# A change to a kernel

A Trainium2 kernel in Tile for eight cores. Each change is traced through the code before it is run; then its result is given, and at the end why.

## The inputs

From the reference program:

~~~python
kernel_name = 'mk_prb_d1_jaxref_r4_bb6ff9'
~~~

The reference program's inputs, by name, type and shape, before any split over the cores:

~~~text
L0_attn_x: bfloat16 [8, 512, 256]
L0_attn_Wq: bfloat16 [256, 256]
L0_attn_bq: bfloat16 [256]
L0_attn_Wk: bfloat16 [256, 256]
L0_attn_bk: bfloat16 [256]
L0_attn_Wv: bfloat16 [256, 256]
L0_attn_bv: bfloat16 [256]
L0_attn_Wo: bfloat16 [256, 256]
L0_attn_bo: bfloat16 [256]
L0_attn_Aq: bfloat16 [8, 256]
L0_attn_Bq: bfloat16 [256, 8]
L0_attn_Av: bfloat16 [8, 256]
L0_attn_Bv: bfloat16 [256, 8]
L0_ffn_router_w: bfloat16 [256, 8]
L0_ffn_router_b: bfloat16 [8]
L0_ffn_we_gate: bfloat16 [8, 256, 256]
L0_ffn_we_up: bfloat16 [8, 256, 256]
L0_ffn_we_down: bfloat16 [8, 256, 256]
~~~

## The kernel

This version passes the check below.

~~~python
import contextlib
import concourse.bass as bass
import concourse.tile as tile
from concourse import mybir
from concourse.libnrt import PhysicalAddress
from concourse.masks import make_identity
from concourse.replica_groups import get_dma_mask_from_physical
from concourse.libnrt import logical_to_physical_core_id
BF16 = mybir.dt.bfloat16
F32 = mybir.dt.float32
AF = mybir.ActivationFunctionType
OP = mybir.AluOpType
AX = mybir.AxisListType
H, D, C, T, E = 16, 16, 256, 512, 8
NQ = 4
P = 128
NB = 16
LIMIT = 256.0 * 256.0
ET = mybir.EngineType
DELAY = 4
def input_shard_spec():
    return {"L0_attn_x": (("core_a", "core_b", "hbm"), None, None)}
def kernel(tc, ins, outs):
    nc = tc.nc
    out = outs[0]
    x_d = ins["L0_attn_x"]
    G = lambda n: ins["L0_attn_" + n]
    Fm = lambda n: ins["L0_ffn_" + n]
    with (
        tc.sbuf_pool(name="const", bufs=1) as cp,
        tc.sbuf_pool(name="work", bufs=3) as wp,
        tc.sbuf_pool(name="pp", bufs=6) as ppool,
        tc.sbuf_pool(name="aa", bufs=2 * (DELAY + 2)) as ap_,
        tc.psum_pool(name="ps_s", bufs=2) as ps_s,
        tc.psum_pool(name="ps_o", bufs=1) as ps_o,
        tc.psum_pool(name="ps_g", bufs=2) as ps_g,
        tc.psum_pool(name="ps_y", bufs=1) as ps_y,
        tc.manual_schedule(),
        contextlib.ExitStack() as stack,
    ):
        warm = cp.tile([P, P], BF16, name="warm")
        nc.vector.memset(warm[:], 0.0)
        A = cp.tile([P, 2, C], BF16, name="A_qv")
        Bl = cp.tile([P, 2, 2, P], BF16, name="B_qv")
        nc.vector.memset(Bl[:], 0.0)
        nc.vector.memset(A[:], 0.0)
        eps_t = cp.tile([P, 1], F32, name="eps_t")
        nc.vector.memset(eps_t[:], 1e-5)
        ones_b = cp.tile([P, P], BF16, name="ones_b")
        nc.vector.memset(ones_b[:], 1.0)
        x_sb = cp.tile([P, NQ, C], BF16, name="x_sb")
        xr = x_d[0].rearrange("(c p) f -> p c f", p=P)
        nc.sync.dma_start(out=x_sb[:, 0:2], in_=xr[:, 0:2])
        nc.scalar.dma_start(out=x_sb[:, 2:4], in_=xr[:, 2:4])
        def loadw(name, eng):
            t = cp.tile([P, 2, C], BF16, name="w_" + name)
            eng.dma_start(out=t[:], in_=G(name).rearrange("(k p) f -> p k f", p=P))
            return t
        Wk = loadw("Wk", nc.sync)
        nc.sync.dma_start(out=Bl[:, 0, :, 0:8], in_=G("Bq").rearrange("(k p) r -> p k r", p=P))
        nc.sync.dma_start(out=Bl[:, 1, :, 0:8], in_=G("Bv").rearrange("(k p) r -> p k r", p=P))
        Wq = loadw("Wq", nc.sync)
        rw = cp.tile([P, 2, E], BF16, name="rw")
        nc.sync.dma_start(out=rw[:], in_=Fm("router_w").rearrange("(k p) e -> p k e", p=P))
        nc.scalar.dma_start(out=A[0:8, 0], in_=G("Aq")[:, :])
        nc.scalar.preload_act_table_set("sqrt_and_others")
        ident = cp.tile([P, P], BF16, name="ident")
        make_identity(nc, ident[:])
        bqk = cp.tile([P, 2, 2], BF16, name="bqk")
        nc.gpsimd.dma_start(out=bqk[:, 1], in_=G("bk").rearrange("(k p) -> p k", p=P))
        nc.gpsimd.dma_start(out=bqk[:, 0], in_=G("bq").rearrange("(k p) -> p k", p=P))
        nc.sync.dma_start(out=A[0:8, 1], in_=G("Av")[:, :])
        Wv = loadw("Wv", nc.sync)
        bvb = cp.tile([P, C], BF16, name="bvb")
        bob = cp.tile([P, C], BF16, name="bob")
        rbb = cp.tile([P, E], BF16, name="rbb")
        nc.sync.dma_start(out=bvb[:], in_=G("bv")[None, :].to_broadcast([P, C]))
        nc.sync.dma_start(out=rbb[:], in_=Fm("router_b")[None, :].to_broadcast([P, E]))
        wg = cp.tile([P, E, 2, C], BF16, name="wg")
        wu = cp.tile([P, E, 2, C], BF16, name="wu")
        wd = cp.tile([P, E, 2, C], BF16, name="wd")
        def loade(t, n, lo, hi):
            nc.sync.dma_start(out=t[:, lo:hi], in_=Fm(n)[lo:hi].rearrange("e (k p) f -> p e k f", p=P))
        loade(wg, "we_gate", 0, 2)
        loade(wu, "we_up", 0, 2)
        Wo = loadw("Wo", nc.sync)
        nc.sync.dma_start(out=bob[:], in_=G("bo")[None, :].to_broadcast([P, C]))
        loade(wg, "we_gate", 2, 4)
        loade(wu, "we_up", 2, 4)
        loade(wd, "we_down", 0, 2)
        for lo in (4, 6):
            loade(wg, "we_gate", lo, lo + 2)
            loade(wu, "we_up", lo, lo + 2)
            loade(wd, "we_down", lo - 2, lo)
        loade(wd, "we_down", 6, 8)
        pari = cp.tile([P, 8], F32, name="pari")
        nc.gpsimd.memset(pari[:], 1.0)
        nc.gpsimd.affine_select(
            out=pari[:], in_=pari[:], compare_op=OP.is_ge, fill=0.0, base=0,
            pattern=[[-16, 8]], channel_multiplier=1,
        )
        nc.gpsimd.affine_select(
            out=pari[:], in_=pari[:], compare_op=OP.is_ge, fill=0.0, base=15,
            pattern=[[16, 8]], channel_multiplier=-1,
        )
        par = cp.tile([P, 2], F32, name="par")
        for j in range(2):
            nc.gpsimd.tensor_tensor(out=par[:, j : j + 1], in0=pari[:, j : j + 1], in1=pari[:, j + 2 : j + 3], op=OP.add)
            nc.gpsimd.tensor_tensor(out=par[:, j : j + 1], in0=par[:, j : j + 1], in1=pari[:, j + 4 : j + 5], op=OP.add)
            nc.gpsimd.tensor_tensor(out=par[:, j : j + 1], in0=par[:, j : j + 1], in1=pari[:, j + 6 : j + 7], op=OP.add)
        hmask = cp.tile([P, 8], BF16, name="hmask")
        nc.gpsimd.tensor_copy(out=hmask[:], in_=pari[:])
        def keep_warm(n):
            for _ in range(n):
                nc.tensor.matmul(ob[:, 0:P], lhsT=warm[:], rhs=warm[:], start=True, stop=True)
        ob = ps_o.tile([P, 512], F32, name="ob")
        yb = ps_y.tile([P, 2, C], F32, name="yb")
        for _ in range(18):
            nc.tensor.matmul(ob[:, 0:P], lhsT=warm[:], rhs=warm[:], start=True, stop=True)
        mv = cp.tile([P, NQ, 2], F32, name="mv")
        rstd = cp.tile([P, NQ], F32, name="rstd")
        xn = cp.tile([P, NQ, C], BF16, name="xn")
        bqkf = cp.tile([P, 2, 2], F32, name="bqkf")
        bkm = cp.tile([P, 2, 2], F32, name="bkm")
        WkT = cp.tile([P, 2, C], BF16, name="WkT")
        WqT = cp.tile([P, 2, C], BF16, name="WqT")
        WvT = cp.tile([P, 2, C], BF16, name="WvT")
        WoT = cp.tile([P, 2, C], BF16, name="WoT")
        BT = cp.tile([P, 2, C], BF16, name="BT")
        xT = cp.tile([P, 2, T], BF16, name="xT")
        xnT = cp.tile([P, 2, T], BF16, name="xnT")
        def stats(cs):
            sts = []
            for c in cs:
                st = wp.tile([P, 6], F32, name="st")
                nc.vector.bn_stats(out=st[:], in_=x_sb[:, c])
                sts.append(st)
            for c, st in zip(cs, sts):
                nc.vector.bn_aggr(out=mv[:, c], in_=st[:])
        def wT(w, lora, pt):
            for kc in range(2):
                for kd in range(2):
                    o = pt[:, kc, kd * P : (kd + 1) * P]
                    nc.tensor.matmul(o, lhsT=w[:, kd, kc * P : (kc + 1) * P], rhs=ident[:], start=True, stop=lora is None)
                    if lora is not None:
                        nc.tensor.matmul(o, lhsT=A[:, lora, kc * P : (kc + 1) * P], rhs=BT[:, lora, kd * P : (kd + 1) * P], start=False, stop=True)
        def transposes(pt, src, cs):
            for i, c in enumerate(cs):
                for k in range(2):
                    nc.tensor.transpose(pt[:, k, i], src[:, c, k * P : (k + 1) * P], ident[:])
        flat = lambda t: t[:].rearrange("p k c t -> p k (c t)")
        half = lambda t, h: t[:, :, h * 2 * P : (h + 1) * 2 * P]
        def norm(eng, c):
            eng.tensor_scalar(
                out=xn[:, c], in0=x_sb[:, c], scalar1=mv[:, c, 0:1], scalar2=rstd[:, c : c + 1],
                op0=OP.subtract, op1=OP.mult,
            )
        stats((0, 1))
        stats((2, 3))
        pr0 = ps_g.tile([P, 2, 2, P], BF16, name="pr0", tag="g")
        transposes(pr0, x_sb, (0, 1))
        nc.scalar.copy(out=half(xT, 0), in_=flat(pr0))
        pr1 = ps_g.tile([P, 2, 2, P], BF16, name="pr1", tag="g")
        transposes(pr1, x_sb, (2, 3))
        nc.scalar.copy(out=half(xT, 1), in_=flat(pr1))
        hw = ps_s.tile([P, 2, C], F32, name="hw", tag="S")
        wT(Wk, None, hw)
        nc.scalar.copy(out=WkT[:], in_=hw[:])
        ptb = ps_g.tile([P, C], F32, name="ptb", tag="g")
        for k in range(2):
            nc.tensor.matmul(ptb[:, k * P : (k + 1) * P], lhsT=Bl[:, 0, k], rhs=ident[:], start=True, stop=True)
        nc.vector.tensor_scalar(out=BT[:, 0], in0=ptb[:], scalar1=4.0, scalar2=None, op0=OP.mult)
        nc.scalar.activation(out=rstd[:], in_=mv[:, :, 1], func=AF.Sqrt, bias=eps_t[:])
        nc.scalar.preload_act_table_set("exp_and_others")
        keep_warm(3)
        hw2 = ps_s.tile([P, 2, C], F32, name="hw2", tag="S")
        wT(Wq, 0, hw2)
        nc.scalar.copy(out=WqT[:], in_=hw2[:])
        pr = ps_g.tile([P, NQ + 1, E], F32, name="pr", tag="g")
        for c in range(NQ):
            for kc in range(2):
                nc.tensor.matmul(pr[:, c], lhsT=xT[:, kc, c * P : (c + 1) * P], rhs=rw[:, kc], start=kc == 0, stop=kc == 1)
        for kc in range(2):
            nc.tensor.matmul(pr[:, NQ], lhsT=ones_b[:], rhs=rw[:, kc], start=kc == 0, stop=kc == 1)
        keep_warm(2)
        nc.vector.reciprocal(out=rstd[:], in_=rstd[:])
        nc.gpsimd.tensor_copy(out=bqkf[:], in_=bqk[:])
        for j in range(2):
            nc.gpsimd.tensor_scalar(out=bkm[:, j], in0=bqkf[:, 1], scalar1=par[:, j : j + 1], scalar2=None, op0=OP.mult)
        for c in range(NQ):
            norm(nc.vector, c)
        px = ps_s.tile([P, 2, 2, P], BF16, name="px", tag="S")
        transposes(px, xn, (0, 1))
        nc.vector.tensor_copy(out=half(xnT, 0), in_=flat(px))
        px2 = ps_g.tile([P, 2, 2, P], BF16, name="px2", tag="g")
        transposes(px2, xn, (2, 3))
        keep_warm(6)
        nc.vector.tensor_copy(out=half(xnT, 1), in_=flat(px2))
        rs = cp.tile([P, NQ + 1, E], F32, name="rs")
        nc.vector.tensor_copy(out=rs[:], in_=pr[:])
        bc = lambda ap: ap.to_broadcast([P, NQ, E])
        tmp = cp.tile([P, NQ, E], F32, name="tmp")
        lg = cp.tile([P, NQ, E], F32, name="lg")
        nc.gpsimd.tensor_tensor(out=tmp[:], in0=rs[:, NQ : NQ + 1].to_broadcast([P, NQ, E]), in1=bc(mv[:, :, 0:1]), op=OP.mult)
        nc.gpsimd.tensor_tensor(out=lg[:], in0=rs[:, 0:NQ], in1=tmp[:], op=OP.subtract)
        nc.gpsimd.tensor_tensor(out=lg[:], in0=lg[:], in1=bc(rstd[:, :, None]), op=OP.mult)
        nc.gpsimd.tensor_tensor(out=lg[:], in0=lg[:], in1=rbb[:, None, :].to_broadcast([P, NQ, E]), op=OP.add)
        qT = cp.tile([P, 2, T], BF16, name="qT")
        kM = cp.tile([P, 2, 2, T], BF16, name="kM")
        def proj(o, w, g, h, sl=None):
            sl = sl or slice(h * 2 * P, (h + 1) * 2 * P)
            for kc in range(2):
                nc.tensor.matmul(o[:, sl], lhsT=w[:, kc, g * P : (g + 1) * P], rhs=xnT[:, kc, sl], start=kc == 0, stop=kc == 1)
        def k_act(o, j, g, sl=slice(0, T)):
            nc.scalar.activation(out=kM[:, j, g, sl], in_=o[:, sl], func=AF.Identity, bias=bkm[:, j, g : g + 1], scale=par[:, j : j + 1])
        def k_dve(o, j, g, sl=slice(0, T)):
            nc.vector.tensor_scalar(out=kM[:, j, g, sl], in0=o[:, sl], scalar1=bqkf[:, 1, g : g + 1], scalar2=par[:, j : j + 1], op0=OP.add, op1=OP.mult)
        def q_ev(eng, o, g, sl=slice(0, T)):
            if eng is nc.scalar:
                nc.scalar.activation(out=qT[:, g, sl], in_=o[:, sl], func=AF.Identity, bias=bqkf[:, 0, g : g + 1])
            else:
                nc.vector.tensor_scalar(out=qT[:, g, sl], in0=o[:, sl], scalar1=bqkf[:, 0, g : g + 1], scalar2=None, op0=OP.add)
        pq0 = ps_s.tile([P, P], F32, name="pq0", tag="S")
        yf = yb[:].rearrange("p a c -> p (a c)")
        proj(ob, WkT, 0, 0)
        proj(pq0, WqT, 0, 0, slice(0, P))
        proj(yf, WkT, 0, 1)
        k_act(ob, 0, 0, slice(0, 2 * P))
        k_dve(yf, 0, 0, slice(2 * P, T))
        q_ev(nc.scalar, pq0, 0, slice(0, P))
        ptiles = {}
        po_t = {}
        gu_t = {}
        a3_t = {}
        y_t = {}
        wb = cp.tile([P, NQ, E, P], BF16, name="wb")
        xb = cp.tile([P, NQ, C], F32, name="xb")
        res = cp.tile([P, NQ, C], BF16, name="res")
        def S(b):
            q, g, p = b // 4, (b % 4) // 2, b % 2
            sa = ps_s.tile([P, 2, 4, P], F32, name="sa", tag="S")
            sb = ps_s.tile([P, 2, 4, P], F32, name="sb", tag="S")
            for kc in range(4):
                for r in range(4):
                    nc.tensor.matmul(
                        (sa, sb)[r // 2][:, r % 2, kc], lhsT=kM[32 * r : 32 * r + 32, p, g, kc * P : (kc + 1) * P],
                        rhs=qT[32 * r : 32 * r + 32, g, q * P : (q + 1) * P], start=True, stop=True,
                    )
            return sa, sb
        def EXP(b, st):
            ps = []
            for s in st:
                pt = ppool.tile([P, 2, 4, P], BF16, name="pexp")
                nc.scalar.activation(out=pt[:], in_=s[:], func=AF.Exp, scale=0.25)
                ps.append(pt)
            ptiles[b] = ps
        def AV(b):
            q, g, p = b // 4, (b % 4) // 2, b % 2
            if b % 4 == 0:
                po_t[q] = ob[:, 0 : H * (D + 1)].rearrange("p (h d) -> p h d", d=D + 1)
            po = po_t[q]
            ps = ptiles.pop(b)
            for r in range(4):
                h = g * 8 + 2 * r + p
                for kc in range(4):
                    nc.tensor.matmul(po[:, h], lhsT=ps[r // 2][:, r % 2, kc], rhs=v1[:, kc, h], start=kc == 0, stop=kc == 3)
        def pair(b, only):
            return [2 * (b % 4) + i for i in range(2) if only is None or i == only]
        def GU(b, only=None):
            q = b // 4
            for e in pair(b, only):
                gu = ps_g.tile([P, 2, 2, P], F32, name="gu", tag="g")
                for a, w in ((0, wg), (1, wu)):
                    for f in range(2):
                        for kc in range(2):
                            nc.tensor.matmul(gu[:, a, f], lhsT=w[:, e, kc, f * P : (f + 1) * P], rhs=xnT[:, kc, q * P : (q + 1) * P], start=kc == 0, stop=kc == 1)
                gu_t[q, e] = gu
        th_t = {}
        def TH(b, only=None):
            q = b // 4
            for e in pair(b, only):
                th = wp.tile([P, 2, P], BF16, name="th")
                nc.scalar.activation(out=th[:], in_=gu_t[q, e][:, 0], func=AF.Tanh, scale=0.5)
                th_t[q, e] = th
        def AA(b, only=None):
            q = b // 4
            for e in pair(b, only):
                gu, th = gu_t.pop((q, e)), th_t.pop((q, e))
                a1 = wp.tile([P, 2, P], BF16, name="a1")
                nc.vector.scalar_tensor_tensor(out=a1[:], in0=th[:], scalar=1.0, in1=gu[:, 0], op0=OP.add, op1=OP.mult)
                a2 = ap_.tile([P, 2, P], BF16, name="a2")
                nc.vector.tensor_tensor(out=a2[:], in0=a1[:], in1=gu[:, 1], op=OP.mult)
                a3_t[q, e] = a2
        def EW(b, only=None):
            TH(b, only)
            AA(b, only)
        def WT(b, only=None, eng=nc.gpsimd):
            q = b // 4
            for e in pair(b, only):
                a2 = a3_t[q, e]
                a3 = ap_.tile([P, 2, P], BF16, name="a3")
                eng.tensor_tensor(out=a3[:], in0=a2[:], in1=wb[:, q, e, None, :].to_broadcast([P, 2, P]), op=OP.mult)
                a3_t[q, e] = a3
        def DN(b, only=None):
            q = b // 4
            if b % 4 == 0:
                y_t[q] = yb[:, q % 2]
            for e in pair(b, only):
                a3 = a3_t.pop((q, e))
                for f in range(2):
                    nc.tensor.matmul(y_t[q], lhsT=a3[:, f], rhs=wd[:, e, f], start=e == 0 and f == 0, stop=e == E - 1 and f == 1)
        on_t = {}
        def NORM(q):
            po = po_t[q]
            rc = wp.tile([P, H], F32, name="rc")
            nc.vector.reciprocal(out=rc[:], in_=po[:, :, D])
            on = wp.tile([P, C], BF16, name="on")
            nc.vector.tensor_tensor(
                out=on[:].rearrange("p (h d) -> p h d", d=D), in0=po[:, :, 0:D],
                in1=rc[:, :, None].to_broadcast([P, H, D]), op=OP.mult,
            )
            on_t[q] = on
        def OTR(q, ev=nc.vector.tensor_copy):
            pot = ob[:, 384:512].bitcast(BF16).rearrange("p (k t) -> p k t", k=2)
            for k in range(2):
                nc.tensor.transpose(pot[:, k], on_t[q][:, k * P : (k + 1) * P], ident[:])
            oT = wp.tile([P, 2, P], BF16, name="oT")
            ev(out=oT[:], in_=pot)
            on_t[q] = oT
        def OPROJ(q):
            oT = on_t.pop(q)
            for k in range(2):
                nc.tensor.matmul(y_t[q], lhsT=oT[:, k], rhs=WoT[:, k], start=False, stop=False)
        def RES(q):
            nc.vector.tensor_tensor(out=res[:, q], in0=y_t[q], in1=xb[:, q], op=OP.add)
        lands = [cp.tile([P, 8, C], BF16, name=f"land{q}") for q in range(NQ)]
        groups = [list(range(8))]
        cc = stack.enter_context(tc.collective(replica_groups=groups, shared_outs=[l[:] for l in lands], sems=NQ))
        def SEND(q):
            land = lands[q]
            recv = cc.sems[q]
            for arm in tc.SwitchCoreId([mybir.EngineType.Pool, mybir.EngineType.SP], n=128):
                rank = arm.logical % 8
                me = arm.pa
                root = PhysicalAddress.from_phys(
                    logical_to_physical_core_id(arm.logical - rank, arm.node_id_4), node_id=arm.node_id_4
                )
                if rank == 0:
                    if q == 0:
                        cc.wait_entry_barrier(synchronizes=[l[:] for l in lands])
                    n = sum(
                        bin(get_dma_mask_from_physical(logical_to_physical_core_id(arm.logical + r, arm.node_id_4), me.phys)).count("1")
                        for r in range(1, 8)
                    )
                    cc.wait_inc(recv, n, acquire=[land[:]])
                    nc.sync.dma_start(out=out[0, q * P : (q + 1) * P], in_=res[:, q])
                    nc.sync.dma_start(out=out[1:8, q * P : (q + 1) * P].rearrange("b p f -> p b f"), in_=land[:, 1:8])
                else:
                    cc.remote_dma(
                        land[:, rank], res[:, q], remote_sem=recv, pid=root.pnc, routing_id=root.rid,
                        dma_engine_mask=get_dma_mask_from_physical(me.phys, root.phys),
                    )
        sqq = cp.tile([P, 2, T], BF16, name="sqq")
        sqk = cp.tile([P, 2, 2, T], BF16, name="sqk")
        m1 = cp.tile([P, 2], BF16, name="m1")
        m2 = cp.tile([1, 2], F32, name="m2")
        flag = cp.tile([1, 1], mybir.dt.int32, name="flag")
        nrm = ob[:, 272:400].rearrange("p (a c g h) -> p a c g h", a=2, c=4, g=2)
        def SQK(g):
            nc.gpsimd.tensor_tensor(out=sqk[:, :, g], in0=kM[:, :, g], in1=kM[:, :, g], op=OP.mult)
        def SQQ():
            nc.vector.tensor_tensor(out=sqq[:], in0=qT[:], in1=qT[:], op=OP.mult)
        def NRMK():
            for g in range(2):
                for c in range(NQ):
                    for j in range(2):
                        nc.tensor.matmul(nrm[:, 1, c, g], lhsT=sqk[:, j, g, c * P : (c + 1) * P], rhs=hmask[:], start=j == 0, stop=j == 1)
        def NRMQ():
            for g in range(2):
                for c in range(NQ):
                    nc.tensor.matmul(nrm[:, 0, c, g], lhsT=sqq[:, g, c * P : (c + 1) * P], rhs=hmask[:], start=True, stop=True)
        def FLAG1():
            nc.vector.tensor_reduce(out=m1[:], in_=ob[:, 272:400].rearrange("p (a n) -> p a n", a=2), op=OP.max, axis=AX.X)
        mT = ob[0:1, 272:400].bitcast(BF16).rearrange("p (a n) -> p a n", a=2)
        def FLAG2():
            for j in range(2):
                nc.tensor.transpose(mT[:, j], m1[:, j : j + 1], ident[:])
        def FLAG3():
            nc.vector.tensor_reduce(out=m2[:], in_=mT, op=OP.max, axis=AX.X)
            nc.vector.tensor_scalar(out=flag[:], in0=m2[:, 0:1], scalar1=m2[:, 1:2], scalar2=LIMIT, op0=OP.mult, op1=OP.is_gt)
        def TRUE_MAX(st):
            kS = cp.tile([P, 2, T], BF16, name="tm_k")
            vS = cp.tile([P, NQ, 8, D + 1], BF16, name="tm_v")
            wS = cp.tile([P, C], BF16, name="tm_w")
            qS = cp.tile([P, P], BF16, name="tm_q")
            with tc.For_i(0, 2) as g:
                nc.vector.tensor_copy(out=kS[:], in_=kM[:, :, bass.ds(g, 1)].rearrange("p j a t -> p j (a t)"))
                nc.vector.tensor_copy(out=vS[:], in_=v1[:, :, bass.ds(g * 8, 8)])
                nc.vector.tensor_copy(out=wS[:], in_=WoT[:, bass.ds(g, 1)].rearrange("p a c -> p (a c)"))
                with tc.For_i(0, NQ) as q:
                    nc.vector.tensor_copy(out=qS[:], in_=qT[:, bass.ds(g, 1), bass.ds(q * P, P)].rearrange("p a t -> p (a t)"))
                    po = ob[:, 0 : 8 * (D + 1)].rearrange("p (h d) -> p h d", d=D + 1)
                    pot = ob[:, 136:200].bitcast(BF16)
                    tp = ob[:, 256:512].bitcast(BF16).rearrange("p (k t) -> p k t", k=NQ)
                    yo = ob[:, 256:512]
                    s_ = yb[:].rearrange("p a c -> p (a c)")
                    for h in range(8):
                        rows = slice(32 * (h // 2), 32 * (h // 2) + 32)
                        nc.tensor.matmul(s_, lhsT=qS[rows], rhs=kS[rows, h % 2], start=True, stop=True)
                        mxn = wp.tile([P, 1], F32, name="tm_m")
                        nc.vector.tensor_reduce(out=mxn[:], in_=s_, op=OP.max, axis=AX.X)
                        nc.vector.tensor_scalar(out=mxn[:], in0=mxn[:], scalar1=-0.25, scalar2=None, op0=OP.mult)
                        pe = wp.tile([P, T], BF16, name="tm_p")
                        nc.scalar.activation(out=pe[:], in_=s_, func=AF.Exp, bias=mxn[:], scale=0.25)
                        for kc in range(NQ):
                            nc.tensor.transpose(tp[:, kc], pe[:, kc * P : (kc + 1) * P], ident[:])
                        pT = wp.tile([P, NQ, P], BF16, name="tm_pT")
                        nc.vector.tensor_copy(out=pT[:], in_=tp)
                        for kc in range(NQ):
                            nc.tensor.matmul(po[:, h], lhsT=pT[:, kc], rhs=vS[:, kc, h], start=kc == 0, stop=kc == 3)
                    rc = wp.tile([P, 8], F32, name="tm_rc")
                    nc.vector.reciprocal(out=rc[:], in_=po[:, :, D])
                    on = wp.tile([P, P], BF16, name="tm_on")
                    nc.vector.tensor_tensor(
                        out=on[:].rearrange("p (h d) -> p h d", d=D), in0=po[:, :, 0:D],
                        in1=rc[:, :, None].to_broadcast([P, 8, D]), op=OP.mult,
                    )
                    nc.tensor.transpose(pot, on[:], ident[:])
                    oT = wp.tile([P, P], BF16, name="tm_oT")
                    nc.vector.tensor_copy(out=oT[:], in_=pot)
                    nc.tensor.matmul(yo, lhsT=oT[:], rhs=wS[:], start=True, stop=True)
                    xq = xb[:, bass.ds(q, 1)].rearrange("p a c -> p (a c)")
                    nc.vector.tensor_tensor(out=xq, in0=xq, in1=yo, op=OP.add)
            nc.vector.memset(qT[:], 0.0)
            nc.vector.memset(WoT[:], 0.0)
            nc.vector.memset(ob[:], 1.0)
            for pt in ptiles[3]:
                nc.vector.memset(pt[:], 1.0)
            for s4 in st:
                nc.vector.memset(s4[:], 0.0)
        st = S(0)
        EXP(0, st)
        ptb1 = ps_g.tile([P, C], F32, name="ptb1", tag="g")
        for k in range(2):
            nc.tensor.matmul(ptb1[:, k * P : (k + 1) * P], lhsT=Bl[:, 1, k], rhs=ident[:], start=True, stop=True)
        k_dve(ob, 1, 0, slice(0, 2 * P))
        k_dve(yf, 1, 0, slice(2 * P, T))
        nc.vector.tensor_scalar(out=BT[:, 1], in0=ptb1[:], scalar1=4.0, scalar2=None, op0=OP.mult)
        mx = cp.tile([P, NQ, 8], F32, name="mx")
        for c in range(NQ):
            nc.vector.max(out=mx[:, c], in_=lg[:, c])
        ex = cp.tile([P, NQ, E], F32, name="ex")
        nc.gpsimd.tensor_tensor(out=ex[:], in0=lg[:], in1=bc(mx[:, :, 0:1]), op=OP.subtract)
        nc.gpsimd.tensor_scalar(out=ex[:], in0=ex[:], scalar1=-80.0, scalar2=None, op0=OP.max)
        msk = cp.tile([P, NQ, E], F32, name="msk")
        nc.vector.tensor_tensor(out=msk[:], in0=lg[:], in1=bc(mx[:, :, 1:2]), op=OP.is_ge)
        pk1 = ob
        for h in range(2):
            proj(pk1, WkT, 1, h)
        k_dve(pk1, 0, 1)
        ptv = ps_g.tile([P, 2, C], F32, name="ptv", tag="g")
        wT(Wv, 1, ptv)
        nc.vector.tensor_copy(out=WvT[:], in_=ptv[:])
        pq1 = ps_g.tile([P, T], F32, name="pq1", tag="g")
        for h in range(2):
            proj(pq1, WqT, 1, h)
        nc.scalar.activation(out=ex[:], in_=ex[:], func=AF.Exp)
        SQK(0)
        nc.gpsimd.tensor_tensor(out=ex[:], in0=ex[:], in1=msk[:], op=OP.mult)
        v1 = cp.tile([P, NQ, H, D + 1], BF16, name="v1")
        nc.gpsimd.memset(v1[:, :, :, D : D + 1], 1.0)
        k_dve(pk1, 1, 1)
        SQK(1)
        nc.gpsimd.tensor_tensor(out=xb[:], in0=x_sb[:], in1=bob[:, None, :].to_broadcast([P, NQ, C]), op=OP.add)
        st = S(1)
        q_ev(nc.scalar, pq1, 1)
        EXP(1, st)
        def v_half(c2):
            pv = ps_g.tile([P, 2, C], F32, name="pv", tag="g")
            for i in range(2):
                c = 2 * c2 + i
                for kc in range(2):
                    nc.tensor.matmul(pv[:, i], lhsT=xnT[:, kc, c * P : (c + 1) * P], rhs=WvT[:, kc], start=kc == 0, stop=kc == 1)
            nc.vector.tensor_tensor(
                out=v1[:, 2 * c2 : 2 * c2 + 2, :, 0:D], in0=pv[:].rearrange("p i (h d) -> p i h d", d=D),
                in1=bvb[:].rearrange("p (h d) -> p h d", d=D)[:, None].to_broadcast([P, 2, H, D]), op=OP.add,
            )
        v_half(0)
        v_half(1)
        pq0b = yf
        proj(pq0b, WqT, 0, 0, slice(P, T))
        GU(0, 0)
        sm = cp.tile([P, NQ], F32, name="sm")
        nc.vector.reduce_sum(out=sm[:], in_=ex[:], axis=AX.X)
        nc.vector.reciprocal(out=sm[:], in_=sm[:])
        wr = cp.tile([P, NQ, E], BF16, name="wr")
        nc.vector.tensor_scalar(out=sm[:], in0=sm[:], scalar1=0.5, scalar2=None, op0=OP.mult)
        nc.vector.tensor_tensor(out=wr[:], in0=ex[:], in1=bc(sm[:, :, None]), op=OP.mult)
        EW(0, 0)
        st = S(2)
        EXP(2, st)
        GU(0, 1)
        AV(0)
        AV(1)
        q_ev(nc.vector, pq0b, 0, slice(P, T))
        SQQ()
        NRMK()
        prt = yf[0 : NQ * E, 0:64].bitcast(BF16)
        nc.tensor.transpose(prt, wr[:].rearrange("p c e -> p (c e)"), ident[:])
        wrT = cp.tile([NQ * E, P], BF16, name="wrT")
        nc.vector.tensor_copy(out=wrT[:], in_=prt)
        wr_d = tc.dram_tile([NQ * E, P], BF16, name="wr_d")
        nc.sync.dma_start(out=wr_d[:], in_=wrT[:])
        for lo, hi in ((0, 1), (1, 4)):
            nc.sync.dma_start(
                out=wb[:, lo:hi].rearrange("p c e t -> p (c e t)"),
                in_=wr_d[lo * E : hi * E].rearrange("j t -> (j t)")[None, :].to_broadcast([P, (hi - lo) * E * P]),
            )
        GU(1, 0)
        EW(0, 1)
        st = S(3)
        NRMQ()
        FLAG1()
        EW(1, 0)
        EXP(3, st)
        GU(1, 1)
        AV(2)
        FLAG2()
        FLAG3()
        wT(Wo, None, yb)
        GU(2, 0)
        TH(1, 1)
        nc.scalar.copy(out=WoT[:], in_=yb[:])
        for b in range(4, NB):
            st = S(b)
            if b == 4:
                unsafe = nc.values_load(flag[:], engines=[ET.PE, ET.Activation, ET.DVE, ET.Pool, ET.SP], min_val=0, max_val=1)
                with tc.If(unsafe > 0, preferred_fallthrough_block=False):
                    TRUE_MAX(st)
                AA(1, 1)
                EW(2, 0)
            EXP(b, st)
            AV(b - 1)
            if b % 4 == 0:
                NORM(b // 4 - 1)
            if b >= DELAY + 1:
                d = b - DELAY - 1
                if d % 4 == 0:
                    OTR(d // 4)
                DN(d)
                if d % 4 == 1:
                    OPROJ(d // 4)
                if d % 4 == 3:
                    RES(d // 4)
            WT(b - 4)
            if b > DELAY + 1 and (b - DELAY - 1) % 4 == 0:
                SEND((b - DELAY - 1) // 4 - 1)
            GU(b - 2, 1)
            GU(b - 1, 0)
            EW(b - 2, 1)
            EW(b - 1, 0)
        GU(NB - 2, 1)
        AV(NB - 1)
        DN(NB - 5)
        WT(NB - 4)
        RES(2)
        GU(NB - 1, 0)
        EW(NB - 2, 1)
        DN(NB - 4)
        WT(NB - 3)
        NORM(3)
        GU(NB - 1, 1)
        EW(NB - 1, 0)
        OTR(3, nc.scalar.copy)
        DN(NB - 3)
        OPROJ(3)
        WT(NB - 2)
        EW(NB - 1, 1)
        WT(NB - 1, 0, nc.vector)
        WT(NB - 1, 1, nc.vector)
        SEND(2)
        DN(NB - 2)
        DN(NB - 1)
        RES(3)
        SEND(3)
~~~

## The check

Each version is built for the chip and then run in the instruction-level simulator with its race detector on. The run must end, and the outputs must be finite and agree with the reference within bounds. A version can fail by a data race, a semaphore race, a deadlock, NaN or inf, wrong values, a read of memory that it has not written, or a refusal by the build. The simulator fills memory that was never written with NaN and refuses most reads of bytes that still belong to an earlier tile. Tile gives a tile its slot at its first write; tiles of one tag take their slots in the order in which the code first writes them, while other ready work may be reordered; a deadlock over slots is found when the kernel is built.

## Change 1, to the kernel above

~~~diff
--- before.py
+++ after.py
@@ -17,7 +17,8 @@
 NB = 16
 LIMIT = 256.0 * 256.0
 ET = mybir.EngineType
-DELAY = 4
+CAP = 64
+LAG = 2
 def input_shard_spec():
     return {"L0_attn_x": (("core_a", "core_b", "hbm"), None, None)}
 def kernel(tc, ins, outs):
@@ -30,7 +31,7 @@
         tc.sbuf_pool(name="const", bufs=1) as cp,
         tc.sbuf_pool(name="work", bufs=3) as wp,
         tc.sbuf_pool(name="pp", bufs=6) as ppool,
-        tc.sbuf_pool(name="aa", bufs=2 * (DELAY + 2)) as ap_,
+        tc.sbuf_pool(name="aa", bufs=4) as ap_,
         tc.psum_pool(name="ps_s", bufs=2) as ps_s,
         tc.psum_pool(name="ps_o", bufs=1) as ps_o,
         tc.psum_pool(name="ps_g", bufs=2) as ps_g,
@@ -110,6 +111,19 @@
             nc.gpsimd.tensor_tensor(out=par[:, j : j + 1], in0=par[:, j : j + 1], in1=pari[:, j + 6 : j + 7], op=OP.add)
         hmask = cp.tile([P, 8], BF16, name="hmask")
         nc.gpsimd.tensor_copy(out=hmask[:], in_=pari[:])
+        tri = cp.tile([P, P], BF16, name="tri")
+        nc.gpsimd.memset(tri[:], 1.0)
+        nc.gpsimd.affine_select(
+            out=tri[:], in_=tri[:], compare_op=OP.is_ge, fill=0.0, base=0, pattern=[[1, P]], channel_multiplier=-1
+        )
+        iota_f = cp.tile([P, CAP], BF16, name="iota_f")
+        nc.gpsimd.iota(out=iota_f[:], pattern=[[1, CAP]], base=1, channel_multiplier=0, allow_small_or_imprecise_dtypes=True)
+        iota_p = cp.tile([P, 1], F32, name="iota_p")
+        for h in range(2):
+            nc.gpsimd.iota(
+                out=iota_p[h * CAP : (h + 1) * CAP], pattern=[[0, 1]], base=1, channel_multiplier=1,
+                allow_small_or_imprecise_dtypes=True,
+            )
         def keep_warm(n):
             for _ in range(n):
                 nc.tensor.matmul(ob[:, 0:P], lhsT=warm[:], rhs=warm[:], start=True, stop=True)
@@ -231,9 +245,10 @@
         ptiles = {}
         po_t = {}
         gu_t = {}
-        a3_t = {}
         y_t = {}
-        wb = cp.tile([P, NQ, E, P], BF16, name="wb")
+        pw = cp.tile([P, 2, NQ, 2, 4], BF16, name="pw")
+        wbp = cp.tile([P, NQ, 2, 4, P], BF16, name="wbp")
+        onehot = cp.tile([P, NQ, 4, 2, CAP], BF16, name="onehot")
         xb = cp.tile([P, NQ, C], F32, name="xb")
         res = cp.tile([P, NQ, C], BF16, name="res")
         def S(b):
@@ -264,51 +279,72 @@
                 h = g * 8 + 2 * r + p
                 for kc in range(4):
                     nc.tensor.matmul(po[:, h], lhsT=ps[r // 2][:, r % 2, kc], rhs=v1[:, kc, h], start=kc == 0, stop=kc == 3)
-        def pair(b, only):
-            return [2 * (b % 4) + i for i in range(2) if only is None or i == only]
-        def GU(b, only=None):
-            q = b // 4
-            for e in pair(b, only):
-                gu = ps_g.tile([P, 2, 2, P], F32, name="gu", tag="g")
-                for a, w in ((0, wg), (1, wu)):
+        def ONEHOT(eng, q, lo=0, hi=4):
+            k = hi - lo
+            eng.tensor_tensor(
+                out=onehot[:, q, lo:hi], in0=iota_f[:, None, None, :].to_broadcast([P, k, 2, CAP]),
+                in1=pw[:, :, q, 1, lo:hi].rearrange("p h j -> p j h")[:, :, :, None].to_broadcast([P, k, 2, CAP]), op=OP.is_equal,
+            )
+        xg_t, th_t, a2_t, pd_t, ds_t, ow_t = {}, {}, {}, {}, {}, {}
+        gd_t = {}
+        def gd(b):
+            if b not in gd_t:
+                gd_t[b] = ps_g.tile([P, 2, C], F32, name="gd", tag="g")
+            return gd_t[b]
+        def GA(n, b):
+            q, j = n // 4, n % 4
+            pg = gd(b)[:, 0].rearrange("p (k s) -> p k s", k=2)
+            for k in range(2):
+                nc.tensor.matmul(
+                    pg[:, k], lhsT=xn[:, q, k * P : (k + 1) * P], rhs=onehot[:, q, j].rearrange("p h s -> p (h s)"), start=True, stop=True
+                )
+            xg = ap_.tile([P, 2, P], BF16, name="xg")
+            nc.vector.tensor_copy(out=xg[:], in_=pg)
+            xg_t[n] = xg
+        def GU(n):
+            gu = ps_g.tile([P, 2, 2, 2, CAP], F32, name="gu", tag="g")
+            xg = xg_t.pop(n)
+            for a, w in ((0, wg), (1, wu)):
+                for h in range(2):
                     for f in range(2):
                         for kc in range(2):
-                            nc.tensor.matmul(gu[:, a, f], lhsT=w[:, e, kc, f * P : (f + 1) * P], rhs=xnT[:, kc, q * P : (q + 1) * P], start=kc == 0, stop=kc == 1)
-                gu_t[q, e] = gu
-        th_t = {}
-        def TH(b, only=None):
-            q = b // 4
-            for e in pair(b, only):
-                th = wp.tile([P, 2, P], BF16, name="th")
-                nc.scalar.activation(out=th[:], in_=gu_t[q, e][:, 0], func=AF.Tanh, scale=0.5)
-                th_t[q, e] = th
-        def AA(b, only=None):
-            q = b // 4
-            for e in pair(b, only):
-                gu, th = gu_t.pop((q, e)), th_t.pop((q, e))
-                a1 = wp.tile([P, 2, P], BF16, name="a1")
-                nc.vector.scalar_tensor_tensor(out=a1[:], in0=th[:], scalar=1.0, in1=gu[:, 0], op0=OP.add, op1=OP.mult)
-                a2 = ap_.tile([P, 2, P], BF16, name="a2")
-                nc.vector.tensor_tensor(out=a2[:], in0=a1[:], in1=gu[:, 1], op=OP.mult)
-                a3_t[q, e] = a2
-        def EW(b, only=None):
-            TH(b, only)
-            AA(b, only)
-        def WT(b, only=None, eng=nc.gpsimd):
-            q = b // 4
-            for e in pair(b, only):
-                a2 = a3_t[q, e]
-                a3 = ap_.tile([P, 2, P], BF16, name="a3")
-                eng.tensor_tensor(out=a3[:], in0=a2[:], in1=wb[:, q, e, None, :].to_broadcast([P, 2, P]), op=OP.mult)
-                a3_t[q, e] = a3
-        def DN(b, only=None):
-            q = b // 4
-            if b % 4 == 0:
+                            nc.tensor.matmul(
+                                gu[:, a, h, f], lhsT=w[:, 2 * (n % 4) + h, kc, f * P : (f + 1) * P],
+                                rhs=xg[:, kc, h * CAP : (h + 1) * CAP], start=kc == 0, stop=kc == 1,
+                            )
+            gu_t[n] = gu
+        def TH(n):
+            th = ap_.tile([P, 2, 2, CAP], BF16, name="th")
+            nc.scalar.activation(out=th[:], in_=gu_t[n][:, 0], func=AF.Tanh, scale=0.5)
+            th_t[n] = th
+        def AA(n):
+            gu, th = gu_t.pop(n), th_t.pop(n)
+            a1 = ap_.tile([P, 2, 2, CAP], BF16, name="a1")
+            nc.vector.scalar_tensor_tensor(out=a1[:], in0=th[:], scalar=1.0, in1=gu[:, 0], op0=OP.add, op1=OP.mult)
+            a2 = ap_.tile([P, 2, 2, CAP], BF16, name="a2")
+            nc.vector.tensor_tensor(out=a2[:], in0=a1[:], in1=gu[:, 1], op=OP.mult)
+            a2_t[n] = a2
+        def DD(n, b, ev=nc.vector.tensor_copy):
+            pd = gd(b)[:, 1]
+            a2 = a2_t.pop(n)
+            for f in range(2):
+                for h in range(2):
+                    nc.tensor.matmul(pd[h * CAP : (h + 1) * CAP], lhsT=a2[:, h, f], rhs=wd[:, 2 * (n % 4) + h, f], start=f == 0, stop=f == 1)
+            ds = ap_.tile([P, C], BF16, name="ds")
+            ev(out=ds[:], in_=pd)
+            ds_t[n] = ds
+        def OW(n):
+            q, j = n // 4, n % 4
+            ow = ap_.tile([P, P], BF16, name="ow")
+            om = wp.tile([P, P], BF16, name="om")
+            nc.gpsimd.tensor_scalar(out=om[:], in0=wbp[:, q, 1, j], scalar1=iota_p[:], scalar2=None, op0=OP.is_equal)
+            nc.gpsimd.tensor_tensor(out=ow[:], in0=om[:], in1=wbp[:, q, 0, j], op=OP.mult)
+            ow_t[n] = ow
+        def SC(n):
+            q, j = n // 4, n % 4
+            if j == 0:
                 y_t[q] = yb[:, q % 2]
-            for e in pair(b, only):
-                a3 = a3_t.pop((q, e))
-                for f in range(2):
-                    nc.tensor.matmul(y_t[q], lhsT=a3[:, f], rhs=wd[:, e, f], start=e == 0 and f == 0, stop=e == E - 1 and f == 1)
+            nc.tensor.matmul(y_t[q], lhsT=ow_t.pop(n)[:], rhs=ds_t.pop(n)[:], start=j == 0, stop=j == 3)
         on_t = {}
         def NORM(q):
             po = po_t[q]
@@ -365,6 +401,7 @@
         m1 = cp.tile([P, 2], BF16, name="m1")
         m2 = cp.tile([1, 2], F32, name="m2")
         flag = cp.tile([1, 1], mybir.dt.int32, name="flag")
+        cmax = cp.tile([1, 1], F32, name="cmax")
         nrm = ob[:, 272:400].rearrange("p (a c g h) -> p a c g h", a=2, c=4, g=2)
         def SQK(g):
             nc.gpsimd.tensor_tensor(out=sqk[:, :, g], in0=kM[:, :, g], in1=kM[:, :, g], op=OP.mult)
@@ -387,8 +424,9 @@
                 nc.tensor.transpose(mT[:, j], m1[:, j : j + 1], ident[:])
         def FLAG3():
             nc.vector.tensor_reduce(out=m2[:], in_=mT, op=OP.max, axis=AX.X)
-            nc.vector.tensor_scalar(out=flag[:], in0=m2[:, 0:1], scalar1=m2[:, 1:2], scalar2=LIMIT, op0=OP.mult, op1=OP.is_gt)
-        def TRUE_MAX(st):
+            nc.vector.tensor_scalar(out=m2[:, 0:1], in0=m2[:, 0:1], scalar1=m2[:, 1:2], scalar2=LIMIT, op0=OP.mult, op1=OP.is_gt)
+            nc.vector.scalar_tensor_tensor(out=flag[:], in0=cmax[:], scalar=float(CAP), in1=m2[:, 0:1], op0=OP.is_gt, op1=OP.max)
+        def SLOW(st):
             kS = cp.tile([P, 2, T], BF16, name="tm_k")
             vS = cp.tile([P, NQ, 8, D + 1], BF16, name="tm_v")
             wS = cp.tile([P, C], BF16, name="tm_w")
@@ -431,6 +469,32 @@
                     nc.tensor.matmul(yo, lhsT=oT[:], rhs=wS[:], start=True, stop=True)
                     xq = xb[:, bass.ds(q, 1)].rearrange("p a c -> p (a c)")
                     nc.vector.tensor_tensor(out=xq, in0=xq, in1=yo, op=OP.add)
+            wS3 = [cp.tile([P, 2, C], BF16, name=f"dm_w{i}") for i in range(3)]
+            xS = cp.tile([P, 2, P], BF16, name="dm_x")
+            w1 = cp.tile([P, 1], F32, name="dm_wt")
+            gu = ob[:].rearrange("p (a f t) -> p a f t", a=2, f=2)
+            with tc.For_i(0, 4) as j:
+                for h in range(2):
+                    for wS_, w in zip(wS3, (wg, wu, wd)):
+                        nc.vector.tensor_copy(out=wS_[:], in_=w[:, bass.ds(j * 2 + h, 1)].rearrange("p e k f -> p (e k) f"))
+                    with tc.For_i(0, NQ) as q:
+                        nc.vector.tensor_copy(out=xS[:], in_=xnT[:, :, bass.ds(q * P, P)])
+                        nc.vector.tensor_copy(out=w1[:], in_=pw[:, h, bass.ds(q, 1), 0, bass.ds(j, 1)].rearrange("p a b -> p (a b)"))
+                        for a in range(2):
+                            for f in range(2):
+                                for kc in range(2):
+                                    nc.tensor.matmul(gu[:, a, f], lhsT=wS3[a][:, kc, f * P : (f + 1) * P], rhs=xS[:, kc], start=kc == 0, stop=kc == 1)
+                        th = wp.tile([P, 2, P], BF16, name="dm_th")
+                        nc.scalar.activation(out=th[:], in_=gu[:, 0], func=AF.Tanh, scale=0.5)
+                        a1 = wp.tile([P, 2, P], BF16, name="dm_a1")
+                        nc.vector.scalar_tensor_tensor(out=a1[:], in0=th[:], scalar=1.0, in1=gu[:, 0], op0=OP.add, op1=OP.mult)
+                        a2 = wp.tile([P, 2, P], BF16, name="dm_a2")
+                        nc.vector.tensor_tensor(out=a2[:], in0=a1[:], in1=gu[:, 1], op=OP.mult)
+                        for f in range(2):
+                            nc.tensor.matmul(yb[:, 0], lhsT=a2[:, f], rhs=wS3[2][:, f], start=f == 0, stop=f == 1)
+                        xq = xb[:, bass.ds(q, 1)].rearrange("p a c -> p (a c)")
+                        nc.vector.scalar_tensor_tensor(out=xq, in0=yb[:, 0], scalar=w1[:], in1=xq, op0=OP.mult, op1=OP.add)
+            nc.vector.memset(wbp[:], 0.0)
             nc.vector.memset(qT[:], 0.0)
             nc.vector.memset(WoT[:], 0.0)
             nc.vector.memset(ob[:], 1.0)
@@ -452,12 +516,21 @@
         ex = cp.tile([P, NQ, E], F32, name="ex")
         nc.gpsimd.tensor_tensor(out=ex[:], in0=lg[:], in1=bc(mx[:, :, 0:1]), op=OP.subtract)
         nc.gpsimd.tensor_scalar(out=ex[:], in0=ex[:], scalar1=-80.0, scalar2=None, op0=OP.max)
-        msk = cp.tile([P, NQ, E], F32, name="msk")
+        msk = cp.tile([P, NQ, E], BF16, name="msk")
         nc.vector.tensor_tensor(out=msk[:], in0=lg[:], in1=bc(mx[:, :, 1:2]), op=OP.is_ge)
         pk1 = ob
         for h in range(2):
             proj(pk1, WkT, 1, h)
         k_dve(pk1, 0, 1)
+        mskf = msk[:].rearrange("p c e -> p (c e)")
+        nc.tensor.matmul(yf[:, 0 : NQ * E], lhsT=tri[:], rhs=mskf, start=True, stop=True)
+        nc.tensor.matmul(yf[0:1, 64 : 64 + NQ * E], lhsT=ones_b[:, 0:1], rhs=mskf, start=True, stop=True)
+        hqj = lambda ap: ap.rearrange("p q (j h) -> p h q j", h=2)
+        nc.vector.tensor_tensor(
+            out=pw[:, :, :, 1], in0=hqj(yf[:, 0 : NQ * E].rearrange("p (q e) -> p q e", e=E)), in1=hqj(msk[:]), op=OP.mult
+        )
+        nc.vector.tensor_reduce(out=cmax[:], in_=yf[0:1, 64 : 64 + NQ * E], op=OP.max, axis=AX.X)
+        ONEHOT(nc.vector, 0, 0, 1)
         ptv = ps_g.tile([P, 2, C], F32, name="ptv", tag="g")
         wT(Wv, 1, ptv)
         nc.vector.tensor_copy(out=WvT[:], in_=ptv[:])
@@ -465,10 +538,11 @@
         for h in range(2):
             proj(pq1, WqT, 1, h)
         nc.scalar.activation(out=ex[:], in_=ex[:], func=AF.Exp)
-        SQK(0)
         nc.gpsimd.tensor_tensor(out=ex[:], in0=ex[:], in1=msk[:], op=OP.mult)
+        ONEHOT(nc.vector, 0, 1, 4)
         v1 = cp.tile([P, NQ, H, D + 1], BF16, name="v1")
         nc.gpsimd.memset(v1[:, :, :, D : D + 1], 1.0)
+        SQK(0)
         k_dve(pk1, 1, 1)
         SQK(1)
         nc.gpsimd.tensor_tensor(out=xb[:], in0=x_sb[:], in1=bob[:, None, :].to_broadcast([P, NQ, C]), op=OP.add)
@@ -489,97 +563,105 @@
         v_half(1)
         pq0b = yf
         proj(pq0b, WqT, 0, 0, slice(P, T))
-        GU(0, 0)
+        GA(0, 1)
         sm = cp.tile([P, NQ], F32, name="sm")
         nc.vector.reduce_sum(out=sm[:], in_=ex[:], axis=AX.X)
         nc.vector.reciprocal(out=sm[:], in_=sm[:])
-        wr = cp.tile([P, NQ, E], BF16, name="wr")
         nc.vector.tensor_scalar(out=sm[:], in0=sm[:], scalar1=0.5, scalar2=None, op0=OP.mult)
-        nc.vector.tensor_tensor(out=wr[:], in0=ex[:], in1=bc(sm[:, :, None]), op=OP.mult)
-        EW(0, 0)
+        nc.vector.tensor_tensor(out=pw[:, :, :, 0], in0=hqj(ex[:]), in1=hqj(bc(sm[:, :, None])), op=OP.mult)
         st = S(2)
         EXP(2, st)
-        GU(0, 1)
         AV(0)
         AV(1)
+        GU(0)
         q_ev(nc.vector, pq0b, 0, slice(P, T))
         SQQ()
+        prt = yf[0 : 2 * NQ * E, 0:64].bitcast(BF16)
+        nc.tensor.transpose(prt, pw[:].rearrange("p h q a j -> p (h q a j)"), ident[:])
+        pwT = cp.tile([2 * NQ * E, P], BF16, name="pwT")
+        nc.vector.tensor_copy(out=pwT[:], in_=prt)
+        pw_d = tc.dram_tile([2, NQ * 8, P], BF16, name="pw_d")
+        nc.sync.dma_start(out=pw_d[:].rearrange("h j t -> (h j) t"), in_=pwT[:])
+        for lo, hi in ((0, 1), (1, 4)):
+            for h in range(2):
+                nc.sync.dma_start(
+                    out=wbp[h * CAP : (h + 1) * CAP, lo:hi].rearrange("p q a j t -> p (q a j t)"),
+                    in_=pw_d[h, lo * 8 : hi * 8].rearrange("j t -> (j t)")[None, :].to_broadcast([CAP, (hi - lo) * 8 * P]),
+                )
+        GA(1, 2)
+        TH(0)
+        st = S(3)
+        AA(0)
         NRMK()
-        prt = yf[0 : NQ * E, 0:64].bitcast(BF16)
-        nc.tensor.transpose(prt, wr[:].rearrange("p c e -> p (c e)"), ident[:])
-        wrT = cp.tile([NQ * E, P], BF16, name="wrT")
-        nc.vector.tensor_copy(out=wrT[:], in_=prt)
-        wr_d = tc.dram_tile([NQ * E, P], BF16, name="wr_d")
-        nc.sync.dma_start(out=wr_d[:], in_=wrT[:])
-        for lo, hi in ((0, 1), (1, 4)):
-            nc.sync.dma_start(
-                out=wb[:, lo:hi].rearrange("p c e t -> p (c e t)"),
-                in_=wr_d[lo * E : hi * E].rearrange("j t -> (j t)")[None, :].to_broadcast([P, (hi - lo) * E * P]),
-            )
-        GU(1, 0)
-        EW(0, 1)
-        st = S(3)
         NRMQ()
         FLAG1()
-        EW(1, 0)
         EXP(3, st)
-        GU(1, 1)
+        ONEHOT(nc.vector, 1)
         AV(2)
         FLAG2()
         FLAG3()
         wT(Wo, None, yb)
-        GU(2, 0)
-        TH(1, 1)
+        GU(1)
+        GA(2, 3)
+        DD(0, 3)
+        TH(1)
         nc.scalar.copy(out=WoT[:], in_=yb[:])
         for b in range(4, NB):
+            n = b - LAG
             st = S(b)
             if b == 4:
                 unsafe = nc.values_load(flag[:], engines=[ET.PE, ET.Activation, ET.DVE, ET.Pool, ET.SP], min_val=0, max_val=1)
                 with tc.If(unsafe > 0, preferred_fallthrough_block=False):
-                    TRUE_MAX(st)
-                AA(1, 1)
-                EW(2, 0)
+                    SLOW(st)
+                OW(0)
+                OW(1)
+            else:
+                TH(n - 1)
             EXP(b, st)
+            GA(n + 1, b)
+            AA(n - 1)
             AV(b - 1)
             if b % 4 == 0:
                 NORM(b // 4 - 1)
-            if b >= DELAY + 1:
-                d = b - DELAY - 1
-                if d % 4 == 0:
-                    OTR(d // 4)
-                DN(d)
-                if d % 4 == 1:
-                    OPROJ(d // 4)
-                if d % 4 == 3:
-                    RES(d // 4)
-            WT(b - 4)
-            if b > DELAY + 1 and (b - DELAY - 1) % 4 == 0:
-                SEND((b - DELAY - 1) // 4 - 1)
-            GU(b - 2, 1)
-            GU(b - 1, 0)
-            EW(b - 2, 1)
-            EW(b - 1, 0)
-        GU(NB - 2, 1)
+            if b % 4 == 1:
+                OTR(b // 4 - 1)
+            DD(n - 1, b)
+            if n % 4 == 0 and n // 4 + 1 < NQ and n > 0:
+                ONEHOT(nc.vector, n // 4 + 1)
+            if b > 4:
+                OW(n - 1)
+            GU(n)
+            for i in range(0 if b == 5 else n - 1, n):
+                if b > 4:
+                    SC(i)
+            if b % 4 == 1:
+                OPROJ(b // 4 - 1)
+            if n % 4 == 0 and b > 4:
+                RES(n // 4 - 1)
+                if n > 4:
+                    SEND(n // 4 - 2)
+        TH(NB - LAG - 1)
+        GA(NB - 1, NB)
         AV(NB - 1)
-        DN(NB - 5)
-        WT(NB - 4)
-        RES(2)
-        GU(NB - 1, 0)
-        EW(NB - 2, 1)
-        DN(NB - 4)
-        WT(NB - 3)
+        AA(NB - LAG - 1)
+        DD(NB - 3, NB)
         NORM(3)
-        GU(NB - 1, 1)
-        EW(NB - 1, 0)
+        OW(NB - 3)
+        GU(NB - 2)
+        SC(NB - 3)
+        TH(NB - 2)
         OTR(3, nc.scalar.copy)
-        DN(NB - 3)
+        AA(NB - 2)
+        DD(NB - 2, NB + 1)
+        OW(NB - 2)
+        GU(NB - 1)
         OPROJ(3)
-        WT(NB - 2)
-        EW(NB - 1, 1)
-        WT(NB - 1, 0, nc.vector)
-        WT(NB - 1, 1, nc.vector)
+        TH(NB - 1)
+        SC(NB - 2)
+        OW(NB - 1)
+        AA(NB - 1)
         SEND(2)
-        DN(NB - 2)
-        DN(NB - 1)
+        DD(NB - 1, NB + 2)
+        SC(NB - 1)
         RES(3)
         SEND(3)
~~~

### Trace

1. Hunks in order.
- DELAY goes; CAP=64 and LAG=2 arrive. Pool `aa` has bufs 4.
- New constants `tri` [P,P], `iota_f` [P,64] BF16, `iota_p` [P,1] F32.
- `wb` becomes `pw` [P,2,4,2,4], `wbp` [P,4,2,4,P], `onehot` [P,4,4,2,64].
- The dense expert helpers become ONEHOT, GA, GU, TH, AA, DD, OW, SC. Tag `g` now serves `gd` and `gu`; `yb` receives SC.
- FLAG3 takes `cmax`. SLOW adds dense expert loops on `ob`, `yb`, `xb` and clears `wbp`.
- `msk` is BF16. Prefix and count matmuls go to `yf`. SQK(0) moves down.
- `pw` is transposed, goes through `pw_d` and is broadcast into `wbp`.
- The loop and tail are reordered.

2. Routing values. `tri` keeps 1 where t - p >= 0, so `lhsT=tri[:]` gives inclusive prefix counts; multiplied by `msk` they are 1..count, or 0 where unselected. All are at most 128, exact in BF16. `hqj` maps e = 2j+h to (h,q,j), matching `w[:, 2 * (n % 4) + h, ...]`. `pw[..., 1]` is written before ONEHOT(0,0,1), and `pw[..., 0]` before the transpose, so all 64 columns are written. Operands have three free dims, as the existing v1 add has.

3. `yf` users. `proj(yf, WkT, 0, 1)` leaves columns 256:512, read by k_dve(yf,0) and k_dve(yf,1), both before the count matmuls in code order. The counts use columns 0:32 and row 0 of 64:96, each start and stop in one matmul. pq0b then uses 128:512. `prt` is `yf[0:64, 0:64]` as BF16, giving [64,128], the transpose of [128,64]. Does a start there destroy a live sum? The Trainium skill's PSUM page says first_mm clears bits, not data, and every earlier group is closed. Same-bank accesses on one tile are tracked, so PE and DVE are ordered.

4. Broadcast. `pwT` rows are (h q a j); `pw_d` is [2,32,P], so row lo*8 of half h starts q=lo. For lo,hi=1,4, 24 rows of 128 go to 3*2*4*128 = 3072 elements of `wbp` per partition, for both halves. Every byte of `wbp` is written before OW(0). OW compares `wbp[:, q, 1, j]` with `iota_p`, 1..64 in each half; both iotas write 64 partitions, so all 128 are defined. GPSIMD touches only SBUF in OW.

5. Slots of tag `g` (two, one bank each). Order: pv, pv, gd1, gu0, gd2, gu1, gd3, gd4, gu2, gd5, gu3. Is there a cycle where two gd come together? gd3 takes the slot of gu0, free after AA(0). gd4 takes gd3's, free after the DD(0,3) copy, which is issued earlier. AA(1) then frees gu1 and GU(2) takes that slot. At a middle trip b=9, n=7: TH(6) precedes EXP(9), GA(8,9) needs gd8 free (DD(5,8) evacuated at b=8), AA(6) frees gu6, GU(7) follows. Tail: gd16 after gd15, GU(14) after AA(13), gd17 after DD(13,16), GU(15) after AA(14), gd18 after gd17. PE, ACT and DVE each issue the releasing work before the taker. No cycle.

6. Dictionary flow. GA(0), GA(1), GA(2) come before the loop; b=4 issues GA(3), b=15 GA(14), the tail GA(15). GU(0), GU(1) are early, b=4 gives GU(2), b=15 GU(13), tail 14 and 15. TH(1) is issued before the loop, and b=4 skips TH; b=5 does TH(2), the tail 13 to 15. DD(0,3) is early, b=4 DD(1), b=15 DD(12), tail 13 to 15. OW(0), OW(1) are at b=4; b=5 OW(2). Each pop has one earlier put. ONEHOT(1) is before the loop, ONEHOT(2) at b=6 ahead of GA(8) at b=9, ONEHOT(3) at b=10 ahead of GA(12) at b=13.

7. Accumulation in `gd`. GA closes both its groups. DD runs f=0,h=0 start on partitions 0:64, then f=0,h=1 start on 64:128, then the f=1 pair without start. Does the second start erase the first? The PSUM page's zero region is bank times written quadrants; quadrants 0-1 and 2-3 are disjoint. K is 128 for both, so no different row tiles arise. GA's half is read by the xg copy before DD writes the bank, tracked by bank. GU's groups close over innermost kc.

8. Accumulation in `yb`, one bank with both q halves. b=5 runs SC(0), SC(1), SC(2), OPROJ(0); b=6 SC(3) with stop, RES(0). b=7 SC(4) starts q=1, only after q=0 has closed. b=9: SC(6), OPROJ(1); b=10: SC(7), RES(1), SEND(0). b=14: SC(11), RES(2), SEND(1). b=15 SC(12); tail SC(13), OPROJ(3), SC(14), SC(15), RES(3). OPROJ never precedes the start, and no other PE write enters that bank meanwhile. `wT(Wo, None, yb)` and its ACT copy are before b=5.

9. Pool depth in `aa`: at b=5 three `ds` (0,1,2) and three `ow` are alive, with four slots each; xg at most two or three. `om` has three, consumed at once. SBUF growth is about 9 KiB on a total far below the limit.

10. `ob`. NRMK and NRMQ still follow AV(1), FLAG1 precedes AV(2), and FLAG2 follows it. OTR(0) at b=5 comes after NORM(0) at b=4, before which AV(3) ran; AV(4) runs after NORM(0). Its columns 384:512 do not meet 0:272.

11. Flag. m2[0] becomes 0 or 1; `cmax > 64`, maxed with it, gives 0 or 1 in int32. `cmax` is written by tensor_reduce before FLAG3. Top-2 of 8 over 128 tokens averages 32, so the fast path is likely. Were SLOW taken, `xb` gains dense terms and `wbp` becomes 0, so `ow` is 0 against iota 1..64 and `ds` stays finite: no NaN. Its dynamic slices have the existing form, and its `ob` and `yb` use is serial.

12. Collective. SEND order stays 0,1,2,3, each after its RES. Rank 0's Pool waiting on peers cannot cycle, since peers do not wait on rank 0's later work.

13. Numbers. The gather is exact; `ds` adds one BF16 rounding, and the weights were BF16 before too.

14. Weighing. No step leaves a fault. The riskiest access is DD's split start in a bank shared with GA, closed by the `f` outer loop with `h` on separate quadrants and by the xg copy issued before it. Remaining doubt lies in builder treatment of iota at partition 64 and the rearranged broadcast. The forecast is a pass.

Verdict before the run: it passes the check (chance of passing: 80 in 100).

### Result

The version passed the check.

## Why change 1 passed

A near version deadlocked:

~~~text
concourse.bass_interp.DeadlockException: Deadlock detected!
Tile dm_w1_880 (needed by I-909, InstTensorCopy from kernel.py::482) is waiting for a slot of tag 'dm_w1' (without tag= or offset=, a tile's tag is its name) of pool 'const' (bufs=1); all of that tag's slots are held by dm_w1_877.
If the tiles on a line above must be live at the same time, raise bufs= for their tag or give some of them another tag.
Core 0, ins I-921, InstTensorScalarPtr from kernel.py::490 deadlocked waiting for instruction I-909, InstTensorCopy from kernel.py::482 to start in instruction I-921
[cut]
~~~

From that version to this one:

~~~diff
--- before.py
+++ after.py
@@ -472,5 +472,5 @@
             wS3 = [cp.tile([P, 2, C], BF16, name=f"dm_w{i}") for i in range(3)]
             xS = cp.tile([P, 2, P], BF16, name="dm_x")
-            w1 = cp.tile([P, 1], F32, name="dm_w1")
+            w1 = cp.tile([P, 1], F32, name="dm_wt")
             gu = ob[:].rearrange("p (a f t) -> p a f t", a=2, f=2)
             with tc.For_i(0, 4) as j:
~~~

The riskiest place is the slot naming inside `SLOW`. A tile without `tag=` or `offset=` uses its name as its tag, as the message says, and pool `const` has one slot per tag.

The comprehension `name=f"dm_w{i}"` over `range(3)` creates `dm_w0`, `dm_w1` and `dm_w2`. The near version also named the scalar weight tile `dm_w1`, so it shared a slot with `wS3[1]`, the staged up-projection weights. That tile is written first, before the inner loop, and is still read by `lhsT=wS3[a][:, kc, f * P : (f + 1) * P]` with a=1, after the scalar's copy in program order.

The scalar therefore waits for a slot whose holder is not finished. The message agrees: `dm_w1_880`, needed by the `InstTensorCopy` I-909, waits while `dm_w1_877` holds the only slot. I-921, likely the later `a1` operation on the same vector queue, waits behind I-909.

Here `name="dm_wt"` gives the scalar its own slot, the only difference between the versions. The other new constants (`tri`, `iota_f`, `iota_p`, `pw`, `wbp`, `onehot`, `cmax`, `pwT`, `dm_x`) have unique names too. A deadlock over slots is found when the kernel is built, so the slot cycle of the near version matters even where `SLOW` is not taken. The rule comes from the message and the code.

On a chip. No chip run of this version is shown, and a pass in the simulator leaves that open.

The trace in hindsight. The forecast was right, but no step compared the tile names in `SLOW` with one another. Step 11 discussed its values, dynamic slices and serial use of `ob` and `yb`; step 9 counted depth only for `aa` and `om`. The risk shown by the near version was therefore left open, and step 14 named DD's split start as riskiest instead.

Step 12 is false in "Rank 0's Pool waiting on peers" as far as the arrivals go: `cc.wait_inc(recv, n, acquire=[land[:]])` only declares the count and holds no engine; rank 0's later reads of `land` wait for it.

The pass settles, for the checker, the doubts over the iota at partition 64 and the rearranged broadcast. Whether any run took `SLOW` is not shown.

To carry over. When a change adds tiles to a pool with `bufs=1`, expand every formatted name and compare it with the literal names, including those inside a branch seldom taken. Without `tag=` or `offset=`, two tiles with one name in such a pool share one tag, and where that tag has one slot the build deadlocks if the first's last use cannot run before the second's first write.
